# Softmax denominator of the attention kernel: fixed probability buffers, two paired key sums by DMA, and the PSUM, semaphore and engine schedule around them

A Trainium2 kernel in raw Bass, reviewed for correctness before it was run.

## The reference

~~~python
import numpy as np
import jax
import jax.numpy as jnp
def _softmax(x, axis=-1):
    return jax.nn.softmax(x, axis=axis)
def _gelu(x):
    return jax.nn.gelu(x, approximate=True)
def _silu(x):
    return jax.nn.silu(x)
def _sigmoid(x):
    return jax.nn.sigmoid(x)
def _layernorm(x, axis=-1, eps=1e-05):
    m = jnp.mean(x, axis=axis, keepdims=True)
    v = jnp.var(x, axis=axis, keepdims=True)
    return (x - m) / jnp.sqrt(v + eps)
def _scatter_add(tgt, idx, src, axis=0):
    return tgt.at[idx].add(src)
def _segment_sum(src, seg, n):
    return jax.ops.segment_sum(src, seg, n)
kernel_name = 'mk_cond_resid_d1_seqx_r2_f433bc'
def setup_inputs(seed: int=0):
    np.random.seed(seed)
    _w = jnp.asarray
    def _rec_inputs():
        import jax
        import jax.numpy as jnp
        _rk = jax.random.key(seed)
        x = 7.22e-05 + 1 * jax.random.normal(jax.random.fold_in(_rk, 1), (16, 512, 512), jnp.float32)
        _lenS = 512 - jax.random.randint(jax.random.fold_in(_rk, 7), (16,), 0, max(1, 512 // 4) + 1, jnp.int32)
        _lenS2 = 512 - jax.random.randint(jax.random.fold_in(_rk, 8), (16,), 0, max(1, 512 // 4) + 1, jnp.int32)
        cond_1024 = 0.00782532 + 1.00527 * jax.random.normal(jax.random.fold_in(_rk, 11), (16, 512), jnp.float32)
        return (x, cond_1024)
    x, cond_1024 = _rec_inputs()
    def _L0_cond_setup():
        import jax, jax.numpy as jnp
        import numpy as np
        EPS = 1e-06
        HEADS = 16
        def _layernorm(x, weight=None):
            mu = jnp.mean(x, axis=-1, keepdims=True)
            var = jnp.var(x, axis=-1, keepdims=True)
            y = (x - mu) / jnp.sqrt(var + EPS)
            return y if weight is None else y * weight
        def _apply_rope(x, position):
            e = x.shape[-1]
            t = x.shape[-2]
            x_rope, x_pass = (x[..., :e // 2], x[..., e // 2:])
            xr = x_rope.reshape(*x_rope.shape[:-1], -1, 2)
            pos = position[:t].reshape(1, 1, t, -1, 2)
            cos, sin = (pos[..., 0], pos[..., 1])
            x0, x1 = (xr[..., 0], xr[..., 1])
            rot = jnp.stack([x0 * cos - x1 * sin, x1 * cos + x0 * sin], axis=-1)
            rot = rot.reshape(*rot.shape[:-2], -1)
            return jnp.concatenate([rot.astype(x.dtype), x_pass], axis=-1)
        key = jax.random.key(seed)
        ks = jax.random.split(key, 8)
        B, T, D, TD = (8, 512, 512, 512)
        e = D // HEADS
        s = 0.02
        return {'x': jax.random.normal(ks[0], (B, T, D), jnp.float32), 'time': jax.random.normal(ks[1], (B, 1, TD), jnp.float32), 'position': jax.random.normal(ks[2], (T, e // 4, 2), jnp.float32), 'mod_w': jax.random.normal(ks[3], (TD, 3 * D), jnp.float32) * s, 'mod_b': jax.random.normal(ks[4], (3 * D,), jnp.float32) * s, 'w_qkv': jax.random.normal(ks[5], (D, 3 * D), jnp.float32) * s, 'w_out': jax.random.normal(ks[6], (D, D), jnp.float32) * s, 'q_norm_w': jnp.ones((e,), jnp.float32), 'k_norm_w': jnp.ones((e,), jnp.float32)}
    _L0_cond_all = _L0_cond_setup()
    _L0_cond_in = {k: v for k, v in _L0_cond_all.items() if k in ('position', 'mod_w', 'mod_b', 'w_qkv', 'w_out', 'q_norm_w', 'k_norm_w')}
    del _L0_cond_all
    return {'x': x, 'cond_1024': cond_1024, 'L0_cond_position': _L0_cond_in['position'], 'L0_cond_mod_w': _L0_cond_in['mod_w'], 'L0_cond_mod_b': _L0_cond_in['mod_b'], 'L0_cond_w_qkv': _L0_cond_in['w_qkv'], 'L0_cond_w_out': _L0_cond_in['w_out'], 'L0_cond_q_norm_w': _L0_cond_in['q_norm_w'], 'L0_cond_k_norm_w': _L0_cond_in['k_norm_w']}
def reference(x, cond_1024, L0_cond_position, L0_cond_mod_w, L0_cond_mod_b, L0_cond_w_qkv, L0_cond_w_out, L0_cond_q_norm_w, L0_cond_k_norm_w):
    import jax
    import jax.numpy as jnp
    def _L0_cond_ref(x, time, position, mod_w, mod_b, w_qkv, w_out, q_norm_w, k_norm_w):
        import jax, jax.numpy as jnp
        import numpy as np
        EPS = 1e-06
        HEADS = 16
        def _layernorm(x, weight=None):
            mu = jnp.mean(x, axis=-1, keepdims=True)
            var = jnp.var(x, axis=-1, keepdims=True)
            y = (x - mu) / jnp.sqrt(var + EPS)
            return y if weight is None else y * weight
        def _apply_rope(x, position):
            e = x.shape[-1]
            t = x.shape[-2]
            x_rope, x_pass = (x[..., :e // 2], x[..., e // 2:])
            xr = x_rope.reshape(*x_rope.shape[:-1], -1, 2)
            pos = position[:t].reshape(1, 1, t, -1, 2)
            cos, sin = (pos[..., 0], pos[..., 1])
            x0, x1 = (xr[..., 0], xr[..., 1])
            rot = jnp.stack([x0 * cos - x1 * sin, x1 * cos + x0 * sin], axis=-1)
            rot = rot.reshape(*rot.shape[:-2], -1)
            return jnp.concatenate([rot.astype(x.dtype), x_pass], axis=-1)
        B, T, D = x.shape
        H = HEADS
        e = D // H
        h = _layernorm(x)
        mod = jax.nn.silu(time) @ mod_w + mod_b
        shift, scale, gate = jnp.split(mod, 3, axis=-1)
        h = h * (scale + 1.0) + shift
        qkv = (h @ w_qkv).reshape(B, T, 3, H, e).transpose(2, 0, 3, 1, 4)
        q, k, v = (qkv[0], qkv[1], qkv[2])
        q = _apply_rope(_layernorm(q, q_norm_w), position)
        k = _apply_rope(_layernorm(k, k_norm_w), position)
        scores = jnp.einsum('bhqe,bhke->bhqk', q, k) / jnp.sqrt(jnp.asarray(e, q.dtype))
        attn = jax.nn.softmax(scores, axis=-1)
        o = jnp.einsum('bhqk,bhke->bhqe', attn, v)
        o = o.transpose(0, 2, 1, 3).reshape(B, T, D)
        return o @ w_out * gate
    x = x + _L0_cond_ref(x, cond_1024[:, None, :], L0_cond_position, L0_cond_mod_w, L0_cond_mod_b, L0_cond_w_qkv, L0_cond_w_out, L0_cond_q_norm_w, L0_cond_k_norm_w)
    return x
_drawn_inputs = setup_inputs
def setup_inputs(seed=0):
    import zlib
    import numpy as np
    out = dict(_drawn_inputs(seed))
    spreads = {'L0_cond_q_norm_w': (1.0, 0.6), 'L0_cond_k_norm_w': (1.0, 0.6)}
    factors = {'cond_1024': 2.747,
     'L0_cond_position': 4.199,
     'L0_cond_mod_w': 2.69,
     'L0_cond_mod_b': 8.0,
     'L0_cond_w_qkv': 2.695,
     'L0_cond_w_out': 2.688}
    for name, (base, spread) in spreads.items():
        noise = np.random.default_rng([zlib.crc32(name.encode()), seed]).standard_normal(out[name].shape)
        drawn = base * np.exp(spread * noise) if base else spread * noise
        out[name] = jnp.asarray(drawn.astype(out[name].dtype))
    for name, factor in factors.items():
        out[name] = (out[name] * factor).astype(out[name].dtype)
    return out
~~~

## The kernel before

This version passed the check below.

Parts that the change does not touch are left out, as marked.

~~~python
from contextlib import ExitStack
import concourse.bass as bass
from concourse import mybir
ALU = mybir.AluOpType
ACT = mybir.ActivationFunctionType
AX = mybir.AxisListType
F32 = mybir.dt.float32
F32R = mybir.dt.float32r
P = 128
NEWTON = 4
def cond_attention_kernel(nc, x, cond, position, mod_w, mod_b, w_qkv, w_out, q_norm_w, k_norm_w, out):
    NB, T, D = x.shape
    E = q_norm_w.shape[0]
    H = D // E
    TT = T // P
    DT = D // P
    HG = P // E
    NG = H // HG
    R = E // 2
    PAIRS = R // 2
    EPS = 1e-6
    SCALE = float(E) ** -0.5
    NT = NB * TT
    NS = NB * NG
    assert TT == 4 and DT == 4 and HG == 4 and NG == 4 and NT == NS
    LAST = NS - 1
    mod_rows = nc.dram_tensor("mod_rows", (NB, 3 * D), F32, kind="Internal").ap()
    x_t = x.rearrange("b (t p) d -> b t p d", p=P)
    out_t = out.rearrange("b (t p) d -> b t p d", p=P)
    def tile(n):
        return 0 <= n < NT
    def group(g):
        return 0 <= g < NS
    def sum_buffer(g):
        return 2 * (g % 2)
    def probs_buffer(g, t):
        return 1 if t % 2 else (sum_buffer(g) if t == 0 else 2 - sum_buffer(g))
    def raw_count(n, j):
        return 1 + n + 2 * j if n < 2 else 2 * n + j + 1
    with ExitStack() as ctx:
        def sb(name, shape, dt=F32):
            return ctx.enter_context(nc.sbuf_tensor(name, shape, dt))
        def sem(name):
            return ctx.enter_context(nc.semaphore(name))
        wqkv_hi = sb("wqkv_hi", [P, DT, 3 * D], F32R)
        wqkv_lo = sb("wqkv_lo", [P, DT, 3 * D], F32R)
# ... lines 47 to 82 left out
        SA = ctx.enter_context(nc.psum_tensor("SA", [P, 2, 512], F32))
        SM = ctx.enter_context(nc.psum_tensor("SM", [P, 2, 512], F32))
        MB = ctx.enter_context(nc.psum_tensor("MB", [P, 2, 512], F32))
        O = ctx.enter_context(nc.psum_tensor("O", [P, 512], F32))
        Y = ctx.enter_context(nc.psum_tensor("Y", [P, 512], F32))
        ld_mod = [sem("ld_shift"), sem("ld_scale"), sem("ld_mgate")]
        ld_w = [sem("ld_wq"), sem("ld_wk"), sem("ld_wv")]
        ld_modb = [sem("ld_b_shift"), sem("ld_b_scale"), sem("ld_b_gate")]
        ld_wout, ld_cond, ld_tables = sem("ld_wout"), sem("ld_cond"), sem("ld_tables")
        ld_x = [sem("ld_x0"), sem("ld_x1")]
        ld_first = [sem("ld_f0"), sem("ld_f1"), sem("ld_f2"), sem("ld_f3")]
        ld_res, st_y, ld_gate, ld_ss, ld_last = (
            sem("ld_res"), sem("st_y"), sem("ld_gate"), sem("ld_ss"), sem("ld_last"))
        st_mod, st_gate = sem("st_mod"), sem("st_gate")
        first_added, second_added, third_added = sem("first_added"), sem("second_added"), sem("third_added")
        xT_done, q_done, k_done, v_done, y_done = (
            sem("xT_done"), sem("q_done"), sem("k_done"), sem("v_done"), sem("y_done"))
        qkT_done, qm_done, cT_done, s_done, pv_step, ones_done = (
            sem("qkT_done"), sem("qm_done"), sem("cT_done"), sem("s_done"), sem("pv_step"), sem("ones_done"))
        siluT_done, mod_partial, mod_first, mod_product = (
            sem("siluT_done"), sem("mod_partial"), sem("mod_first"), sem("mod_product"))
        h_hi, squared, raw_out, v_out, o_out, qk_high = (
            sem("h_hi"), sem("squared"), sem("raw_out"), sem("v_out"), sem("o_out"), sem("qk_high"))
        cT_out, s_exp, sum_ln, sum_ready = sem("cT_out"), sem("s_exp"), sem("sum_ln"), sem("sum_ready")
        root_ln, root_guess, first_ln, first_guess = (
            sem("root_ln"), sem("root_guess"), sem("first_ln"), sem("first_guess"))
        w_high = [sem("wq_high"), sem("wk_high"), sem("wv_high")]
        cond_exp, mod_out, gate_out, wout_high = sem("cond_exp"), sem("mod_out"), sem("gate_out"), sem("wout_high")
        x_stats, ss_done, newton_step, x_norm, qk_norm = (
            sem("x_stats"), sem("ss_done"), sem("newton_step"), sem("x_norm"), sem("qk_norm"))
        x_scaled, h_lo, qk_low, max_out, o_scaled, y_gated = (
            sem("x_scaled"), sem("h_lo"), sem("qk_low"), sem("max_out"), sem("o_scaled"), sem("y_gated"))
        o_high, o_low, last_high, last_low, wout_low = (
            sem("o_high"), sem("o_low"), sem("last_high"), sem("last_low"), sem("wout_low"))
        ident_ready, silu_step, silu_ready, siluT_ready, sel_step, parts_out = (
            sem("ident_ready"), sem("silu_step"), sem("silu_ready"), sem("siluT_ready"), sem("sel_step"),
            sem("parts_out"))
        w_step, table_step, tables_ready, stats_set, last_added = (
            sem("w_step"), sem("table_step"), sem("tables_ready"), sem("stats_set"), sem("last_added"))
        w_centred = [sem("wq_centred"), sem("wk_centred")]
        first_stat, first_step = sem("first_stat"), sem("first_step")
        w_low = [sem("wq_low"), sem("wk_low"), sem("wv_low")]
# ... lines 125 to 149 left out
        def x_buffers(n):
            if n < 2:
                return tuple(a[:, 1, n, :].rearrange("p (c t) -> p c t", c=DT) for a in (qk_hi, qk_lo))
            return hT_hi[:, n % 2], hT_lo[:, n % 2]
        def head_rows(i):
            return slice(E * i, E * (i + 1))
        def qm_bank(i):
# ... lines 157 to 161 left out
        def _(sp):
# ... lines 163 to 186 left out
            def load_x(n):
                sp.wait_ge(xT_done, n - 3 if n < TT + 2 else n - 1)
                sp.dma_start(xin[:, n % 2, :], x_t[n // TT, n % TT]).then_inc(ld_x[n % 2], 16)
            def load_gate(b):
# ... lines 191 to 229 left out
            store(NT - 5)
            sp.wait_ge(qkT_done, 2 * NS)
            for t in range(TT):
                sp.dma_start(last_res[t], x_t[NB - 1, t]).then_inc(ld_last, 16)
# ... lines 234 to 239 left out
        def _(pe):
            def transpose_x(n):
# ... lines 242 to 245 left out
                if n - 6 >= 0:
                    pe.wait_ge(s_exp, 2 * (TT * (n - 6) + 1) + 2)
                for k in range(DT):
                    mm = pe.transpose(SA[:, 1, k * P:(k + 1) * P], x_rows(n)[:, k * P:(k + 1) * P], ident[:])
                mm.then_inc(xT_done, 1)
            def project(n, j, bank):
                x_hi, x_lo = x_buffers(n)
                cols = slice(j * D, (j + 1) * D)
# ... lines 254 to 263 left out
                for k in range(DT):
                    mm = pe.matmul(bank, x_hi[:, k, :], wqkv_lo[:, k, cols], start=False, stop=(k == DT - 1))
                mm.then_inc((q_done, k_done, v_done)[j], 1)
            def project_out(n, bank, first, last):
                for m in range(first, last):
                    g, (o, w) = m // 3, ((o_hi, wout_hi), (o_hi, wout_lo), (o_lo, wout_hi))[m % 3]
                    mm = pe.matmul(bank, o[:, g, :], w[:, g, :], start=(m == 0), stop=(m == 11))
                if last == 12:
                    mm.then_inc(y_done, 1)
            def project_last(t, first, last):
                bank = last_banks[t]
# ... lines 275 to 278 left out
                if last == NG:
                    mm.then_inc(y_done, 1)
            def transpose_qk(g, j):
                b, i = g // NG, g % NG
# ... lines 283 to 286 left out
                elif j == 0:
                    pe.wait_ge(max_out, 2 * TT * g)
                for t in range(TT):
                    mm = pe.transpose(MB[:, j, t * P:(t + 1) * P], rows[:, b % 2, t, j, i * P:(i + 1) * P], ident[:])
                mm.then_inc(qkT_done, 1)
            def scores_by_query(g, t):
                n = TT * g + t
                if t == 0:
                    pe.wait_ge(qk_low, 2 * g + 2)
                    if g == 0:
                        pe.wait_ge(mod_out, 4)
                if t == 1 and g >= 2:
                    pe.wait_ge(sum_ln, g - 1)
                if n > 0:
                    pe.wait_ge(max_out, 2 * n)
                if g > 0:
                    pe.wait_ge(s_exp, 2 * (n - TT) + 1)
                cols = slice(t * P, (t + 1) * P)
                for i in range(HG):
                    r = head_rows(i)
                    mm = pe.matmul(qm_bank(i), qk_hi[r, g % 2, 0, cols], qk_hi[r, g % 2, 1, :], start=True, stop=True)
                mm.then_inc(qm_done, 1)
            def transpose_c(g):
                pe.wait_ge(max_out, 2 * TT * (g + 1))
                if g > 0:
                    pe.wait_ge(s_exp, 2 * TT * g)
                for t in range(TT):
                    mm = pe.transpose(SA[:, 0, t * P:(t + 1) * P].bitcast(F32R), cst[:, t, :], ident_r[:])
                mm.then_inc(cT_done, 1)
            def scores_by_key(g, t):
                n = TT * g + t
# ... lines 318 to 322 left out
                if n > 0:
                    pe.wait_ge(s_exp, 2 * n)
                if group(g + 1) or t == 0:
                    pe.wait_ge(max_out, 2 * (n + TT - 1) + 1)
                if t == 2 and tile(g + 6):
                    pe.wait_ge(h_hi, g + 7)
# ... lines 329 to 336 left out
                for i in range(HG):
                    r = head_rows(i)
                    mm = pe.matmul(s_bank(i), ones_r[r, :], cT[r, :], start=False, stop=True)
                mm.then_inc(s_done, 1)
            def weigh_values(g, t):
                n = TT * g + t
                b = g // NG
                pe.wait_ge(s_exp, 2 * n + 2)
                pe.wait_ge(v_out, TT * b + t + 1)
                if t == 0:
                    if g > 0:
                        pe.wait_ge(o_out, g)
                    else:
                        pe.wait_ge(gate_out, 1)
                for i in range(HG):
                    h = HG * (g % NG) + i
                    mm = pe.matmul(O[head_rows(i), :], vals[:, b % 2, t, E * h:E * (h + 1)],
                                   probs[:, probs_buffer(g, t), i, :],
                                   start=(t == 0), stop=(t == TT - 1), skip_group_check=True)
                mm.then_inc(pv_step, 1)
            def add_over_keys(g, bank, buffers):
                for m, a in enumerate(buffers):
                    for i in range(HG):
                        mm = pe.matmul(bank[head_rows(i), :], ones_r[:, 0:E].bitcast(F32), probs[:, a, i, :],
                                       start=(m == 0), stop=(m == len(buffers) - 1), skip_group_check=True)
                mm.then_inc(ones_done, 1)
            pe.wait_ge(consts, 5)
            pe.wait_ge(silu_ready, 1)
            for c in range(DT):
                mm = pe.transpose(SA[:, 0, c * NB:(c + 1) * NB], silu_sb[:, c * P:(c + 1) * P], ident[0:NB, 0:NB])
            mm.then_inc(siluT_done, 1)
            def modulation_parts(j, bank):
                pe.wait_ge(ld_mod[j], 16)
                for c in range(DT):
                    mm = pe.matmul(bank[head_rows(c), :], siluT[:, c, :], modw_raw[j][:, c, :],
                                   start=True, stop=True, skip_group_check=True)
                mm.then_inc(mod_partial, 1)
            pe.wait_ge(siluT_ready, 1)
            modulation_parts(1, SM[:, 1, :])
            modulation_parts(0, SM[:, 0, :])
            pe.wait_ge(sel_step, 4)
            for j in (1, 0):
                pe.wait_ge(parts_out, 2 - j)
                pe.matmul(MB[:, j, :], sel_first, parts_sb[:, j, :], start=True, stop=True).then_inc(mod_first, 1)
            for j in (1, 0):
                pe.matmul(SM[0:NB, j, :], sel, parts_sb[:, j, :], start=True, stop=True).then_inc(mod_product, 1)
            transpose_x(0)
            project(0, 0, Y[:])
# ... lines 385 to 411 left out
            pe.wait_ge(parts_out, 3)
            pe.matmul(O[0:NB, :], sel, parts_sb[:, 2, :], start=True, stop=True).then_inc(mod_product, 1)
            transpose_qk(0, 0)
            transpose_qk(0, 1)
# ... lines 416 to 427 left out
            for s in range(LAST + 1):
# ... lines 429 to 436 left out
                    scores_by_query(s + 1, 0)
                if tile(s + 4):
                    if tile(s + 5):
                        pe.wait_ge(raw_out, raw_count(s + 5, 1))
                    else:
                        pe.wait_ge(y_gated, s - 5)
                    project(s + 4, 2, Y[:])
                scores_by_key(s, 1)
                if s > 0:
                    pe.wait_ge(third_added, 16 * s)
                    if group(s + 1):
                        pe.wait_ge(max_out, 2 * TT * (s + 1) + 2)
                    add_over_keys(s - 1, MB[:, 0, :], (sum_buffer(s - 1),))
                weigh_values(s, 0)
                if group(s + 1):
                    scores_by_query(s + 1, 1)
                n = s - 5
                if n >= 0:
                    if n == 0:
                        pe.wait_ge(wout_low, 1)
                    pe.wait_ge(o_low, n + 1)
                    if tile(s + 4):
# ... lines 459 to 475 left out
                    project(s + 6, 0, Y[:])
                if s == LAST:
                    pe.wait_ge(o_low, s - 3)
                    pe.wait_ge(y_gated, s - 4)
                    project_out(s - 4, Y[:], 0, 12)
                    pe.wait_ge(last_low, 2)
                    pe.wait_ge(max_out, 2 * TT * NS)
                    project_last(0, 0, 2)
                scores_by_key(s, 3)
                weigh_values(s, 2)
                if group(s + 1):
                    scores_by_query(s + 1, 3)
                if tile(s + 6):
                    pe.wait_ge(raw_out, raw_count(s + 6, 0))
                    project(s + 6, 1, Y[:])
                if s == LAST:
                    pe.wait_ge(sum_ln, s)
                    project_last(1, 0, 2)
                    pe.wait_ge(y_gated, s - 3)
                    project_last(2, 0, 2)
            pe.wait_ge(last_low, 3)
            for t in range(3):
                project_last(t, 2, 3)
            weigh_values(LAST, 3)
            pe.wait_ge(second_added, NS)
            add_over_keys(LAST, SM[:, 0, :], (sum_buffer(LAST), probs_buffer(LAST, 3)))
            project_last(3, 0, 3)
            pe.wait_ge(last_low, NG)
            for t in range(TT):
                project_last(t, 3, 4)
        @block.scalar
        def _(act):
            act.preload_act_table_set("natural_log_exp_and_others")
            act.wait_ge(ld_cond, 16)
            act.activation(silu_sb, cond_sb, ACT.Exp, scale=-1.0).then_inc(cond_exp, 1)
            def weight_high(j):
                act.activation(wqkv_hi[:, :, j * D:(j + 1) * D], w_raw[j], ACT.Copy).then_inc(w_high[j], 1)
            def x_high(n):
                act.wait_ge(xT_done, n + 1)
# ... lines 515 to 518 left out
            def guess_first_roots():
                act.wait_ge(stats_set, 2)
                act.wait_ge(first_stat, 2 * TT)
                act.activation(first_rstd[:], first_stats[:, :, 1], ACT.Ln, bias=eps[:]).then_inc(first_ln, 1)
                act.wait_ge(first_ln, 1)
                act.activation(first_rstd[:], first_rstd[:], ACT.Exp, scale=-0.5).then_inc(first_guess, 1)
            def guess_roots(n):
# ... lines 526 to 530 left out
                if n > 2:
                    act.wait_ge(qk_norm, n - 2)
                act.activation(ln_var[:], stats[:, 1:], ACT.Ln, bias=eps[:]).then_inc(root_ln, 1)
                act.wait_ge(root_ln, n - 1)
                act.activation(rstd[:], ln_var[:], ACT.Exp, scale=-0.5).then_inc(root_guess, 1)
            def move_qk(n, j, bank):
                b, t = n // TT, n % TT
                act.wait_ge((q_done, k_done)[j], n + 1)
                if t == 0 and j == 0:
                    if b > 1:
                        act.wait_ge(qkT_done, 2 * NG * (b - 1))
                    elif b == 1:
                        act.wait_ge(mod_partial, 2)
                act.activation(rows[:, b % 2, t, j, :], bank, ACT.Copy).then_inc(raw_out, 1)
            def square(n, j):
                act.wait_ge(raw_out, raw_count(n, j))
                if n > 0 or j > 0:
                    act.wait_ge(ss_done, 2 * n + j)
                act.activation(squares[:], rows[:, (n // TT) % 2, n % TT, j, :], ACT.Square, scale=SCALE
                               ).then_inc(squared, 1)
            def move_v(n, bank):
                b, t = n // TT, n % TT
                act.wait_ge(v_done, n + 1)
# ... lines 554 to 559 left out
                if b > 1:
                    act.wait_ge(pv_step, TT * (NG * (b - 2) + 3) + t + 1)
                act.activation(vals[:, b % 2, t, :], bank, ACT.Copy).then_inc(v_out, 1)
            def move_c(g):
                act.wait_ge(cT_done, g + 1)
                if g > 0:
                    act.wait_ge(s_done, TT * g)
                act.activation(cT[:], SA[:, 0, :], ACT.Copy).then_inc(cT_out, 1)
            def high_qk(g, j):
                act.wait_ge(qkT_done, 2 * g + j + 1)
                if g == 1:
                    act.wait_ge(v_done, 2)
                elif g > 1:
                    act.wait_ge(s_done, TT * (g - 1))
                act.activation(qk_hi[:, g % 2, j, :], MB[:, j, :], ACT.Copy).then_inc(qk_high, 1)
            def move_o(g):
                b = g // NG
                act.wait_ge(pv_step, TT * (g + 1))
                if g == 0:
                    act.wait_ge(st_gate, 16)
                if g == NG:
                    act.wait_ge(wout_low, 1)
                if b > 1:
                    act.wait_ge(o_low, TT * (b - 1))
                act.activation(oT[:, b % 2, g % NG, :], O[:], ACT.Copy).then_inc(o_out, 1)
            def output_high(n):
                b, cols = n // TT, slice((n % TT) * P, (n % TT + 1) * P)
                act.wait_ge(o_scaled, NG * (b + 1))
                if n > 0:
                    act.wait_ge(y_done, n)
                act.activation(o_hi[:], oT[:, b % 2, :, cols], ACT.Copy).then_inc(o_high, 1)
            def log_sums(g, bank):
                act.wait_ge(ones_done, g + 1)
                if g > 0:
                    act.wait_ge(o_scaled, g)
                else:
                    act.wait_ge(parts_out, 3)
                act.activation(sum_inv[:], bank, ACT.Ln).then_inc(sum_ln, 1)
            def inverse_sums(g):
                act.wait_ge(sum_ln, g + 1)
                act.activation(sum_inv[:], sum_inv[:], ACT.Exp, scale=-1.0).then_inc(sum_ready, 1)
            def key_exponentials(g, t, half):
                n = TT * g + t
                if half == 0:
                    act.wait_ge(s_done, n + 1)
                    if t == 0:
                        if g > 0:
                            act.wait_ge(pv_step, n - 1)
                            act.wait_ge(second_added, g)
                        else:
                            act.wait_ge(w_low[0], 1)
                            act.wait_ge(w_low[1], 1)
                    elif t == 1 and g > 0:
                        act.wait_ge(pv_step, n - 1)
                        act.wait_ge(third_added, 16 * g)
                    elif t == 2:
                        if g > 0:
                            act.wait_ge(ones_done, g)
                        else:
                            act.wait_ge(mod_partial, 3)
                    elif t == 3:
                        act.wait_ge(pv_step, n - 1)
                        act.wait_ge(first_added, 16 * (g + 1))
                a = probs_buffer(g, t)
                if half == 0:
                    act.activation(probs[:, a, 2:4, :], SM[:], ACT.Exp).then_inc(s_exp, 1)
                else:
                    act.activation(probs[:, a, 0:2, :], SA[:], ACT.Exp).then_inc(s_exp, 1)
            act.wait_ge(w_centred[0], 1)
            weight_high(0)
            for j in (1, 0):
                act.wait_ge(mod_first, 2 - j)
                act.activation(shift_scale[:, j, :], MB[:, j, :], ACT.Copy, bias=float(j)).then_inc(mod_out, 1)
            guess_first_roots()
            for j in (1, 0):
                act.wait_ge(mod_product, 2 - j)
                act.activation(mod_sb[:, j, :], SM[0:NB, j, :], ACT.Copy, bias=float(j)).then_inc(mod_out, 1)
            x_high(0)
            act.wait_ge(ld_w[2], 16)
# ... lines 639 to 671 left out
            act.wait_ge(mod_product, 3)
            act.activation(mod_sb[:, 2, :], O[0:NB, :], ACT.Copy).then_inc(gate_out, 1)
            high_qk(0, 0)
            high_qk(0, 1)
# ... lines 676 to 681 left out
            for s in range(LAST + 1):
# ... lines 683 to 688 left out
                key_exponentials(s, 0, 0)
                key_exponentials(s, 0, 1)
                if tile(s + 5):
                    square(s + 5, 1)
                if s > 0:
                    move_o(s - 1)
                if tile(s + 4):
                    move_v(s + 4, Y[:])
                key_exponentials(s, 1, 0)
                if s > 0:
                    log_sums(s - 1, MB[:, 0, :])
                key_exponentials(s, 1, 1)
                if s > 0:
                    inverse_sums(s - 1)
                if tile(s + 6):
                    x_high(s + 6)
                if tile(s + 5):
                    guess_roots(s + 7)
                key_exponentials(s, 2, 0)
                key_exponentials(s, 2, 1)
                if s == LAST:
                    output_high(s - 4)
                if s == 1:
                    act.wait_ge(ld_wout, 16)
                    act.activation(wout_hi[:], wout_raw, ACT.Copy).then_inc(wout_high, 1)
                if tile(s + 6):
                    move_qk(s + 6, 0, Y[:])
                key_exponentials(s, 3, 0)
                key_exponentials(s, 3, 1)
                if tile(s + 6):
                    square(s + 6, 0)
                if 0 <= s - 4 and s < LAST:
                    output_high(s - 4)
            log_sums(LAST, SM[:, 0, :])
            inverse_sums(LAST)
        @block.vector
        def _(dve):
            dve.wait_ge(consts, 5)
            dve.tensor_copy(ident_r[:], ident[:]).then_inc(ident_ready, 1)
            dve.memset(eps[:], EPS).then_inc(stats_set, 1)
            dve.memset(stats[:], 1.0).then_inc(stats_set, 1)
            dve.wait_ge(cond_exp, 1)
            dve.tensor_scalar(silu_sb, silu_sb, 1.0, None, ALU.add).then_inc(silu_step, 1)
            dve.wait_ge(silu_step, 1)
            dve.reciprocal(silu_sb, silu_sb).then_inc(silu_step, 1)
# ... lines 734 to 743 left out
            dve.tensor_copy(siluT.rearrange("p c (two b) -> p c two b", two=2),
                            SA[:, 0, 0:DT * NB].rearrange("p (c b) -> p c b", c=DT).unsqueeze(2)
                            .to_broadcast([P, DT, 2, NB])).then_inc(siluT_ready, 1)
            def modulation_sum(m, j, bank):
                dve.wait_ge(ld_modb[j], 16)
                dve.wait_ge(mod_partial, m + 1)
                dve.tensor_tensor(parts_sb[:, j, :], bank, bias_rows[j], ALU.add).then_inc(parts_out, 1)
            def first_statistics(n):
                dve.wait_ge(ld_first[n], 16)
# ... lines 753 to 785 left out
            def inverse_roots(n):
# ... lines 787 to 790 left out
                if n > 2:
                    dve.wait_ge(newton_step, done)
                dve.tensor_scalar(half_var[:], stats[:, 1:], EPS, -0.5, ALU.add, ALU.mult).then_inc(newton_step, 1)
                dve.wait_ge(root_guess, n - 1)
                dve.tensor_tensor(newton[:], rstd[:], rstd[:], ALU.mult).then_inc(newton_step, 1)
# ... lines 796 to 833 left out
            def maxima(g, t):
                n = TT * g + t
                dve.wait_ge(qm_done, n + 1)
                if t == 0 and g > 0:
                    dve.wait_ge(cT_done, g)
                heads = cst[:, t, :].rearrange("p (h e) -> p h e", e=E)
                for half, bank in enumerate((SM, MB)):
                    dve.tensor_reduce(heads[:, 2 * half:2 * half + 2, 0], bank[:], AX.X, ALU.max, negate=True
                                      ).then_inc(max_out, 1)
            def add_third_keys(g):
                to = probs[:, sum_buffer(g)].rearrange("p h n -> p (h n)")
                dve.wait_ge(s_exp, 2 * (TT * g + 2) + 2)
                dve.wait_ge(first_added, 16 * (g + 1))
                dve.tensor_tensor(to, to, probs[:, probs_buffer(g, 2)].rearrange("p h n -> p (h n)"), ALU.add
                                  ).then_inc(second_added, 1)
            def apply_gate(n, bank, to):
                dve.wait_ge(y_done, n + 1)
                if n % TT == 0:
                    dve.wait_ge(ld_gate, 16 * (n // TT + 1))
                if 0 < n < NT - TT:
                    dve.wait_ge(res_added, n)
                dve.tensor_tensor(to, bank, gate[:], ALU.mult).then_inc(y_gated, 1)
            def last_parts(g):
                dve.wait_ge(o_scaled, NS - NG + g + 1)
                if g == 0:
                    dve.wait_ge(v_done, NT)
                if g == 2:
                    dve.wait_ge(s_done, TT * (NS - 1))
                dve.tensor_copy(last_hi[g], oT[:, 1, g, :]).then_inc(last_high, 1)
                dve.wait_ge(last_high, g + 1)
                dve.tensor_tensor(last_lo[g], oT[:, 1, g, :], last_hi[g].bitcast(F32), ALU.subtract
                                  ).then_inc(last_low, 1)
            def weight_mean(j):
                dve.wait_ge(ld_w[j], 16)
                w = w_raw[j].rearrange("p c (h e) -> p c h e", e=E)
                dve.tensor_reduce(w_mean[:, j], w, AX.X, ALU.add).then_inc(w_step, 1)
                dve.wait_ge(w_step, 2 * j + 1)
                dve.tensor_scalar(w_mean[:, j], w_mean[:, j], 1.0 / E, None, ALU.mult).then_inc(w_step, 1)
# ... lines 872 to 955 left out
            for s in range(LAST + 1):
# ... lines 957 to 960 left out
                    aggregate_x(s + 7)
                if s > 0 and tile(s + 5):
                    square_sums(s + 5, 0)
                if group(s + 1):
                    low_qk(s + 1, 0)
                    low_qk(s + 1, 1)
                    maxima(s + 1, 0)
                if tile(s + 5):
                    square_sums(s + 5, 1)
                if group(s + 1):
                    maxima(s + 1, 1)
                if tile(s + 6):
                    x_low(s + 6)
                if s - 5 >= 0:
                    apply_gate(s - 5, Y[:], gated[:])
                if tile(s + 5):
                    inverse_roots(s + 7)
                    normalize_qk(s + 5)
                if group(s + 1):
                    maxima(s + 1, 2)
                add_third_keys(s)
                if s == 1:
                    dve.wait_ge(wout_high, 1)
                    dve.tensor_tensor(wout_lo[:], wout_raw, wout_hi[:].bitcast(F32), ALU.subtract
                                      ).then_inc(wout_low, 1)
                if group(s + 1):
                    maxima(s + 1, 3)
                if s == LAST:
                    last_parts(0)
                    last_parts(1)
                    last_parts(2)
                    apply_gate(s - 4, Y[:], gated[:])
            dve.wait_ge(sum_ready, NS)
            dve.wait_ge(pv_step, TT * NS)
            dve.tensor_tensor(oT[:, 1, NG - 1, :], O[:], sum_inv[:], ALU.mult).then_inc(o_scaled, 1)
            last_parts(NG - 1)
            dve.wait_ge(ld_last, 16 * TT)
            for t in range(TT):
                n = NT - TT + t
                apply_gate(n, last_banks[t], last_gated[t])
                dve.wait_ge(y_gated, n + 1)
                dve.tensor_tensor(last_res[t], last_res[t], last_gated[t], ALU.add).then_inc(last_added, 1)
        @block.gpsimd
        def _(pool):
            pool.memset(ident[:], 0.0).then_inc(consts, 1)
            for rows_of_bias in bias_rows:
                pool.memset(rows_of_bias, 0.0).then_inc(bias_set, 1)
            pool.memset(ones_r[:].bitcast(F32), 1.0).then_inc(consts, 1)
            pool.memset(cst[:].bitcast(F32), 0.0).then_inc(consts, 1)
            pool.wait_ge(consts, 3)
            pool.affine_select(out=ident[:], in_=ident[:], compare_op=ALU.not_equal, fill=1.0, base=0,
                               pattern=[[-1, P]], channel_multiplier=1).then_inc(consts, 2)
            def weight_low(j):
                pool.wait_ge(w_high[j], 1)
                cols = slice(j * D, (j + 1) * D)
                pool.tensor_tensor(wqkv_lo[:, :, cols], w_raw[j], wqkv_hi[:, :, cols].bitcast(F32), ALU.subtract
                                   ).then_inc(w_low[j], 1)
            def rotate(n, j):
                pool.wait_ge(qk_norm, n + 1)
                b, t = n // TT, n % TT
                m = 6 * n + 3 * j
# ... lines 1022 to 1024 left out
                if m > 0:
                    pool.wait_ge(rope_step, m)
                pool.tensor_tensor(pair_part[:].rearrange("p h (i two) -> p h i two", two=2), swapped,
                                   rope_pair[:, t, j, :].rearrange("p (i two) -> p i two", two=2)
                                   .unsqueeze(1).to_broadcast([P, H, PAIRS, 2]), ALU.mult
                                   ).then_inc(rope_step, 1)
                pool.wait_ge(rope_step, m + 1)
                pool.tensor_tensor(r, r, rope_same[:, t, j, :].unsqueeze(1).to_broadcast([P, H, E]),
                                   ALU.mult).then_inc(rope_step, 1)
                pool.wait_ge(rope_step, m + 2)
                pool.tensor_tensor(r[:, :, 0:R], r[:, :, 0:R], pair_part[:], ALU.add).then_inc(rope_step, 1)
            def add_residual(n):
                pool.wait_ge(y_gated, n + 1)
                pool.wait_ge(ld_res, 16 * (n + 1))
                pool.tensor_tensor(xres[:], xres[:], gated[:], ALU.add).then_inc(res_added, 1)
            def add_keys(g, t):
                pool.wait_ge(s_exp, 2 * (TT * g + t) + 2)
                if t == 1:
                    pool.wait_ge(pv_step, TT * g + 1)
                else:
                    pool.wait_ge(second_added, g + 1)
                pool.dma_start(probs[:, sum_buffer(g)].rearrange("p h n -> p (h n)"),
                               probs[:, probs_buffer(g, t)].rearrange("p h n -> p (h n)"), accum_op=ALU.add
                               ).then_inc(first_added if t == 1 else third_added, 16)
            def scale_o(g):
                o = oT[:, (g // NG) % 2, g % NG, :]
                pool.wait_ge(sum_ready, g + 1)
                pool.wait_ge(o_out, g + 1)
                pool.tensor_tensor(o, o, sum_inv[:], ALU.mult).then_inc(o_scaled, 1)
            def output_low(n):
                b, cols = n // TT, slice((n % TT) * P, (n % TT + 1) * P)
                pool.wait_ge(o_high, n + 1)
                pool.tensor_tensor(o_lo[:], oT[:, b % 2, :, cols], o_hi[:].bitcast(F32), ALU.subtract
                                   ).then_inc(o_low, 1)
            weight_low(0)
            weight_low(2)
            pool.wait_ge(tables_ready, 1)
            for n in range(5):
                rotate(n, 0)
                rotate(n, 1)
            for s in range(LAST + 1):
                add_keys(s, 1)
                if s > 0:
                    scale_o(s - 1)
                if s - 5 >= 0:
                    add_residual(s - 5)
                if tile(s + 5):
                    rotate(s + 5, 0)
                    rotate(s + 5, 1)
                if s < LAST:
                    add_keys(s, 3)
                if s - 4 >= 0:
                    output_low(s - 4)
            add_residual(LAST - 4)
_INS = ["x", "cond_1024", "L0_cond_position", "L0_cond_mod_w", "L0_cond_mod_b", "L0_cond_w_qkv",
        "L0_cond_w_out", "L0_cond_q_norm_w", "L0_cond_k_norm_w"]
def kernel(**inputs):
    import numpy as _np
    import concourse.bacc as _bacc
    from concourse import mybir as _mybir
# ... lines 1085 to 1087 left out
    for name in _INS:
        a = _np.ascontiguousarray(inputs[name])
        arrays[f"in_{name}_dram"] = a
        args.append(nc.dram_tensor(f"in_{name}_dram", a.shape, _mybir.dt.from_np(a.dtype),
                                   kind="ExternalInput").ap())
    shape = tuple(inputs["x"].shape)
    args.append(nc.dram_tensor("out_0_dram", shape, _mybir.dt.float32, kind="ExternalOutput").ap())
# ... lines 1095 to 1098 left out
~~~

## The change

The change takes the third key-tile addition off VectorE. Key tiles 0 and 1 of a group are summed by one accumulating DMA and tiles 2 and 3 by another, and TensorE reduces each pair over the keys with a ones matmul into `MB[:, 0, :]` (the last group's second pair into `SM[:, 0, :]`). ScalarE copies the first partial denominator into `sum_inv`, VectorE adds the second, and Ln and Exp follow as before. The probability buffers no longer alternate by group, so the buffer choice depends on `t` alone.

~~~diff
--- before.py
+++ after.py
@@ -30,12 +30,10 @@
     def tile(n):
         return 0 <= n < NT
     def group(g):
         return 0 <= g < NS
-    def sum_buffer(g):
-        return 2 * (g % 2)
-    def probs_buffer(g, t):
-        return 1 if t % 2 else (sum_buffer(g) if t == 0 else 2 - sum_buffer(g))
+    def probs_buffer(t):
+        return 1 if t % 2 else t
     def raw_count(n, j):
         return 1 + n + 2 * j if n < 2 else 2 * n + j + 1
     with ExitStack() as ctx:
         def sb(name, shape, dt=F32):
@@ -93,9 +91,9 @@
         ld_first = [sem("ld_f0"), sem("ld_f1"), sem("ld_f2"), sem("ld_f3")]
         ld_res, st_y, ld_gate, ld_ss, ld_last = (
             sem("ld_res"), sem("st_y"), sem("ld_gate"), sem("ld_ss"), sem("ld_last"))
         st_mod, st_gate = sem("st_mod"), sem("st_gate")
-        first_added, second_added, third_added = sem("first_added"), sem("second_added"), sem("third_added")
+        first_added, second_added = sem("first_added"), sem("second_added")
         xT_done, q_done, k_done, v_done, y_done = (
             sem("xT_done"), sem("q_done"), sem("k_done"), sem("v_done"), sem("y_done"))
         qkT_done, qm_done, cT_done, s_done, pv_step, ones_done = (
             sem("qkT_done"), sem("qm_done"), sem("cT_done"), sem("s_done"), sem("pv_step"), sem("ones_done"))
@@ -103,16 +101,18 @@
             sem("siluT_done"), sem("mod_partial"), sem("mod_first"), sem("mod_product"))
         h_hi, squared, raw_out, v_out, o_out, qk_high = (
             sem("h_hi"), sem("squared"), sem("raw_out"), sem("v_out"), sem("o_out"), sem("qk_high"))
         cT_out, s_exp, sum_ln, sum_ready = sem("cT_out"), sem("s_exp"), sem("sum_ln"), sem("sum_ready")
+        first_summed = sem("first_summed")
         root_ln, root_guess, first_ln, first_guess = (
             sem("root_ln"), sem("root_guess"), sem("first_ln"), sem("first_guess"))
         w_high = [sem("wq_high"), sem("wk_high"), sem("wv_high")]
         cond_exp, mod_out, gate_out, wout_high = sem("cond_exp"), sem("mod_out"), sem("gate_out"), sem("wout_high")
         x_stats, ss_done, newton_step, x_norm, qk_norm = (
             sem("x_stats"), sem("ss_done"), sem("newton_step"), sem("x_norm"), sem("qk_norm"))
         x_scaled, h_lo, qk_low, max_out, o_scaled, y_gated = (
             sem("x_scaled"), sem("h_lo"), sem("qk_low"), sem("max_out"), sem("o_scaled"), sem("y_gated"))
+        sum_added = sem("sum_added")
         o_high, o_low, last_high, last_low, wout_low = (
             sem("o_high"), sem("o_low"), sem("last_high"), sem("last_low"), sem("wout_low"))
         ident_ready, silu_step, silu_ready, siluT_ready, sel_step, parts_out = (
             sem("ident_ready"), sem("silu_step"), sem("silu_ready"), sem("siluT_ready"), sem("sel_step"),
@@ -295,9 +295,11 @@
                     pe.wait_ge(qk_low, 2 * g + 2)
                     if g == 0:
                         pe.wait_ge(mod_out, 4)
                 if t == 1 and g >= 2:
-                    pe.wait_ge(sum_ln, g - 1)
+                    pe.wait_ge(sum_added, g - 1)
+                if t == 3 and g >= 1:
+                    pe.wait_ge(first_summed, g)
                 if n > 0:
                     pe.wait_ge(max_out, 2 * n)
                 if g > 0:
                     pe.wait_ge(s_exp, 2 * (n - TT) + 1)
@@ -350,16 +352,16 @@
                         pe.wait_ge(gate_out, 1)
                 for i in range(HG):
                     h = HG * (g % NG) + i
                     mm = pe.matmul(O[head_rows(i), :], vals[:, b % 2, t, E * h:E * (h + 1)],
-                                   probs[:, probs_buffer(g, t), i, :],
+                                   probs[:, probs_buffer(t), i, :],
                                    start=(t == 0), stop=(t == TT - 1), skip_group_check=True)
                 mm.then_inc(pv_step, 1)
-            def add_over_keys(g, bank, buffers):
-                for m, a in enumerate(buffers):
-                    for i in range(HG):
-                        mm = pe.matmul(bank[head_rows(i), :], ones_r[:, 0:E].bitcast(F32), probs[:, a, i, :],
-                                       start=(m == 0), stop=(m == len(buffers) - 1), skip_group_check=True)
+            def add_over_keys(g, t, bank):
+                pe.wait_ge(first_added if t == 0 else second_added, 16 * (g + 1))
+                for i in range(HG):
+                    mm = pe.matmul(bank[head_rows(i), :], ones_r[:, 0:E].bitcast(F32), probs[:, t, i, :],
+                                   start=True, stop=True, skip_group_check=True)
                 mm.then_inc(ones_done, 1)
             pe.wait_ge(consts, 5)
             pe.wait_ge(silu_ready, 1)
             for c in range(DT):
@@ -442,12 +444,11 @@
                         pe.wait_ge(y_gated, s - 5)
                     project(s + 4, 2, Y[:])
                 scores_by_key(s, 1)
                 if s > 0:
-                    pe.wait_ge(third_added, 16 * s)
                     if group(s + 1):
                         pe.wait_ge(max_out, 2 * TT * (s + 1) + 2)
-                    add_over_keys(s - 1, MB[:, 0, :], (sum_buffer(s - 1),))
+                    add_over_keys(s - 1, 2, MB[:, 0, :])
                 weigh_values(s, 0)
                 if group(s + 1):
                     scores_by_query(s + 1, 1)
                 n = s - 5
@@ -481,25 +482,27 @@
                     pe.wait_ge(last_low, 2)
                     pe.wait_ge(max_out, 2 * TT * NS)
                     project_last(0, 0, 2)
                 scores_by_key(s, 3)
+                if group(s + 1):
+                    pe.wait_ge(max_out, 2 * TT * (s + 1) + 6)
+                add_over_keys(s, 0, MB[:, 0, :])
                 weigh_values(s, 2)
                 if group(s + 1):
                     scores_by_query(s + 1, 3)
                 if tile(s + 6):
                     pe.wait_ge(raw_out, raw_count(s + 6, 0))
                     project(s + 6, 1, Y[:])
                 if s == LAST:
-                    pe.wait_ge(sum_ln, s)
+                    pe.wait_ge(first_summed, NS)
                     project_last(1, 0, 2)
                     pe.wait_ge(y_gated, s - 3)
                     project_last(2, 0, 2)
             pe.wait_ge(last_low, 3)
             for t in range(3):
                 project_last(t, 2, 3)
             weigh_values(LAST, 3)
-            pe.wait_ge(second_added, NS)
-            add_over_keys(LAST, SM[:, 0, :], (sum_buffer(LAST), probs_buffer(LAST, 3)))
+            add_over_keys(LAST, 2, SM[:, 0, :])
             project_last(3, 0, 3)
             pe.wait_ge(last_low, NG)
             for t in range(TT):
                 project_last(t, 3, 4)
@@ -587,15 +590,18 @@
                 act.wait_ge(o_scaled, NG * (b + 1))
                 if n > 0:
                     act.wait_ge(y_done, n)
                 act.activation(o_hi[:], oT[:, b % 2, :, cols], ACT.Copy).then_inc(o_high, 1)
-            def log_sums(g, bank):
-                act.wait_ge(ones_done, g + 1)
+            def move_first_sum(g):
+                act.wait_ge(ones_done, 2 * g + 1)
                 if g > 0:
                     act.wait_ge(o_scaled, g)
                 else:
                     act.wait_ge(parts_out, 3)
-                act.activation(sum_inv[:], bank, ACT.Ln).then_inc(sum_ln, 1)
+                act.activation(sum_inv[:], MB[:, 0, :], ACT.Copy).then_inc(first_summed, 1)
+            def log_sums(g):
+                act.wait_ge(sum_added, g + 1)
+                act.activation(sum_inv[:], sum_inv[:], ACT.Ln).then_inc(sum_ln, 1)
             def inverse_sums(g):
                 act.wait_ge(sum_ln, g + 1)
                 act.activation(sum_inv[:], sum_inv[:], ACT.Exp, scale=-1.0).then_inc(sum_ready, 1)
             def key_exponentials(g, t, half):
@@ -603,25 +609,24 @@
                 if half == 0:
                     act.wait_ge(s_done, n + 1)
                     if t == 0:
                         if g > 0:
-                            act.wait_ge(pv_step, n - 1)
-                            act.wait_ge(second_added, g)
+                            act.wait_ge(ones_done, 2 * g - 1)
                         else:
                             act.wait_ge(w_low[0], 1)
                             act.wait_ge(w_low[1], 1)
                     elif t == 1 and g > 0:
                         act.wait_ge(pv_step, n - 1)
-                        act.wait_ge(third_added, 16 * g)
+                        act.wait_ge(second_added, 16 * g)
                     elif t == 2:
                         if g > 0:
-                            act.wait_ge(ones_done, g)
+                            act.wait_ge(ones_done, 2 * g)
                         else:
                             act.wait_ge(mod_partial, 3)
                     elif t == 3:
                         act.wait_ge(pv_step, n - 1)
                         act.wait_ge(first_added, 16 * (g + 1))
-                a = probs_buffer(g, t)
+                a = probs_buffer(t)
                 if half == 0:
                     act.activation(probs[:, a, 2:4, :], SM[:], ACT.Exp).then_inc(s_exp, 1)
                 else:
                     act.activation(probs[:, a, 0:2, :], SA[:], ACT.Exp).then_inc(s_exp, 1)
@@ -694,12 +699,11 @@
                     move_o(s - 1)
                 if tile(s + 4):
                     move_v(s + 4, Y[:])
                 key_exponentials(s, 1, 0)
-                if s > 0:
-                    log_sums(s - 1, MB[:, 0, :])
                 key_exponentials(s, 1, 1)
                 if s > 0:
+                    log_sums(s - 1)
                     inverse_sums(s - 1)
                 if tile(s + 6):
                     x_high(s + 6)
                 if tile(s + 5):
@@ -713,14 +717,15 @@
                     act.activation(wout_hi[:], wout_raw, ACT.Copy).then_inc(wout_high, 1)
                 if tile(s + 6):
                     move_qk(s + 6, 0, Y[:])
                 key_exponentials(s, 3, 0)
+                move_first_sum(s)
                 key_exponentials(s, 3, 1)
                 if tile(s + 6):
                     square(s + 6, 0)
                 if 0 <= s - 4 and s < LAST:
                     output_high(s - 4)
-            log_sums(LAST, SM[:, 0, :])
+            log_sums(LAST)
             inverse_sums(LAST)
         @block.vector
         def _(dve):
             dve.wait_ge(consts, 5)
@@ -839,14 +844,12 @@
                 heads = cst[:, t, :].rearrange("p (h e) -> p h e", e=E)
                 for half, bank in enumerate((SM, MB)):
                     dve.tensor_reduce(heads[:, 2 * half:2 * half + 2, 0], bank[:], AX.X, ALU.max, negate=True
                                       ).then_inc(max_out, 1)
-            def add_third_keys(g):
-                to = probs[:, sum_buffer(g)].rearrange("p h n -> p (h n)")
-                dve.wait_ge(s_exp, 2 * (TT * g + 2) + 2)
-                dve.wait_ge(first_added, 16 * (g + 1))
-                dve.tensor_tensor(to, to, probs[:, probs_buffer(g, 2)].rearrange("p h n -> p (h n)"), ALU.add
-                                  ).then_inc(second_added, 1)
+            def add_sums(g, bank):
+                dve.wait_ge(ones_done, 2 * g + 2)
+                dve.wait_ge(first_summed, g + 1)
+                dve.tensor_tensor(sum_inv[:], sum_inv[:], bank, ALU.add).then_inc(sum_added, 1)
             def apply_gate(n, bank, to):
                 dve.wait_ge(y_done, n + 1)
                 if n % TT == 0:
                     dve.wait_ge(ld_gate, 16 * (n // TT + 1))
@@ -966,8 +969,10 @@
                     low_qk(s + 1, 1)
                     maxima(s + 1, 0)
                 if tile(s + 5):
                     square_sums(s + 5, 1)
+                if s > 0:
+                    add_sums(s - 1, MB[:, 0, :])
                 if group(s + 1):
                     maxima(s + 1, 1)
                 if tile(s + 6):
                     x_low(s + 6)
@@ -977,9 +982,8 @@
                     inverse_roots(s + 7)
                     normalize_qk(s + 5)
                 if group(s + 1):
                     maxima(s + 1, 2)
-                add_third_keys(s)
                 if s == 1:
                     dve.wait_ge(wout_high, 1)
                     dve.tensor_tensor(wout_lo[:], wout_raw, wout_hi[:].bitcast(F32), ALU.subtract
                                       ).then_inc(wout_low, 1)
@@ -989,8 +993,9 @@
                     last_parts(0)
                     last_parts(1)
                     last_parts(2)
                     apply_gate(s - 4, Y[:], gated[:])
+            add_sums(LAST, SM[:, 0, :])
             dve.wait_ge(sum_ready, NS)
             dve.wait_ge(pv_step, TT * NS)
             dve.tensor_tensor(oT[:, 1, NG - 1, :], O[:], sum_inv[:], ALU.mult).then_inc(o_scaled, 1)
             last_parts(NG - 1)
@@ -1038,15 +1043,12 @@
                 pool.wait_ge(ld_res, 16 * (n + 1))
                 pool.tensor_tensor(xres[:], xres[:], gated[:], ALU.add).then_inc(res_added, 1)
             def add_keys(g, t):
                 pool.wait_ge(s_exp, 2 * (TT * g + t) + 2)
-                if t == 1:
-                    pool.wait_ge(pv_step, TT * g + 1)
-                else:
-                    pool.wait_ge(second_added, g + 1)
-                pool.dma_start(probs[:, sum_buffer(g)].rearrange("p h n -> p (h n)"),
-                               probs[:, probs_buffer(g, t)].rearrange("p h n -> p (h n)"), accum_op=ALU.add
-                               ).then_inc(first_added if t == 1 else third_added, 16)
+                pool.wait_ge(pv_step, TT * g + t)
+                pool.dma_start(probs[:, probs_buffer(t - 1)].rearrange("p h n -> p (h n)"),
+                               probs[:, probs_buffer(t)].rearrange("p h n -> p (h n)"), accum_op=ALU.add
+                               ).then_inc(first_added if t == 1 else second_added, 16)
             def scale_o(g):
                 o = oT[:, (g // NG) % 2, g % NG, :]
                 pool.wait_ge(sum_ready, g + 1)
                 pool.wait_ge(o_out, g + 1)
@@ -1070,10 +1072,9 @@
                     add_residual(s - 5)
                 if tile(s + 5):
                     rotate(s + 5, 0)
                     rotate(s + 5, 1)
-                if s < LAST:
-                    add_keys(s, 3)
+                add_keys(s, 3)
                 if s - 4 >= 0:
                     output_low(s - 4)
             add_residual(LAST - 4)
 _INS = ["x", "cond_1024", "L0_cond_position", "L0_cond_mod_w", "L0_cond_mod_b", "L0_cond_w_qkv",
~~~

## The check

The check is the build for the chip, then a run in the instruction-level simulator with its race detector on. The run must end, and the outputs must be finite and agree with the reference within bounds. The ways it can end:

A. it passes
B. a data race: two accesses to the same memory (SBUF, PSUM or DRAM) that nothing orders, a PSUM bank conflict among them
C. a semaphore race: a wait that different increments can meet, or an increment or clear that is not ordered with a wait and can change what the wait sees
D. deadlock or hang: instructions wait on each other for ever, whether the build finds the cycle, the simulator stops, or the run times out
E. NaN or inf turns up in an output or on the way
F. wrong values: finite, but they differ from the reference by more than the check allows
G. a read of memory that was never written or still holds another tile's data, or an access out of bounds
H. the build refuses the kernel: no space, an operand or instruction that the hardware rules do not allow, or a check of the builder such as low-precision accumulation
I. the chip stops the program with an error

## The review, before the run

The input is (16, 512, 512), so NB = 16, NT = NS = 64 and LAST = 63.

**Probability buffers.** Each reuse is ordered.
- Buffer 0 is rewritten by `key_exponentials(g, 0)` after `ones_done >= 2g-1`. The PE order is (0,0), (0,2), (1,0), …, so `add_over_keys(g,0)` makes the count 2g+1 and `add_over_keys(g,2)` makes it 2g+2. The value 2g-1 is therefore the last reader of buffer 0.
- Buffer 2 waits for `2 * g`, which is `add_over_keys(g-1, 2)`.
- Buffer 1 waits for `second_added` at t = 1 and `first_added` at t = 3, each with `pv_step`.
- The accumulating DMA writes buffer t-1 only after `pool.wait_ge(pv_step, TT * g + t)`, which is `weigh_values(g, t-1)`.
- The start-up waits (`w_low`, `mod_partial`) still cover buffers 0, 1 and 2 in group 0.

**Bank `MB[:, 0, :]`.**
- The second sum is read by `add_sums`, and `scores_by_query(g, 1)` waits for `sum_added >= g-1`.
- The first sum is read by `move_first_sum`, and `scores_by_query(g, 3)` waits for `first_summed >= g`.
- Both sums wait for the preceding maxima (`+2` and `+6`).
- On trip 63 there is no `scores_by_query`. The second write is still ordered: `scores_by_key(63, 3)` waits for `s_exp` of tile 2, which ScalarE produces after `log_sums(62)` waited on `sum_added`.
- The final sum in `SM[:, 0, :]` follows `weigh_values(63, 3)`, which waits for the exponentials that read SM.

**`sum_inv`.** The chain is `o_scaled`, `first_summed`, `sum_added`, `sum_ln`, `sum_ready`. Each has one increment per group and a matching wait.

**DMA semaphores.** Each accumulate has landed before the next one on the same semaphore is issued, because an exponential in between waits for it.

**Numerics and operands.** The denominator is the same sum in another order. `add_sums` takes one PSUM input. Nothing is read unwritten.

**Ordinary trips.** The new waits can all be met. Pool reaches `add_keys(s, 3)` late in trip s. PE needs `second_added` for group s only in trip s+1. The `o_low` that PE needs in trip s, at `pe.wait_ge(o_low, n + 1)` with n = s-5, comes from Pool's trip s-1.

**Last trip.** This place deserves the least trust. Before the change Pool skipped the tile-3 add there (`if s < LAST:`). Now `add_keys(s, 3)` runs on every trip, ahead of `output_low(s - 4)` in Pool's in-order stream. PE has a special case on that trip:

`if s == LAST:` `pe.wait_ge(o_low, s - 3)` … `project_out(s - 4, Y[:], 0, 12)` … and only then `scores_by_key(s, 3)`.

With s = 63:
1. PE waits for `o_low >= 60`. `output_low(n)` is the only increment and runs with n = s-4 from s = 4 on, so the count is 59 after trip 62. The 60th is `output_low(59)`, in Pool's trip 63.
2. Pool is stopped before it in `add_keys(63, 3)`, on `s_exp >= 2*(252+3)+2 = 512`. The `pv_step >= 255` wait behind it is no better, since that is `weigh_values(63, 2)`.
3. The 511th and 512th `s_exp` come from `key_exponentials(63, 3, 0/1)`. ScalarE is held there on `s_done >= 256`.
4. The 256th `s_done` is `scores_by_key(63, 3)`, which PE issues after the wait in step 1.

So PE waits for Pool, Pool for ScalarE, and ScalarE for PE. Nothing else increments `o_low`, `s_exp` or `s_done`. ScalarE already hoists `output_high(s - 4)` above the tile-3 exponentials on the last trip for this PE order, but Pool's matching `output_low` has no such hoist. Trips 0 to 62 complete, so the stop comes near the end of the run. No ordering fault was found before that point.

Chances: A 3%, B 2%, C 1%, D 92%, E 0%, F 1%, G 0%, H 1%, I 0%.

Forecast: D.

## The result

The version deadlocked.

~~~text
DeadlockException: Deadlock detected!
simulate(): machine quiescent with 5 timeline(s) still parked — deadlock:
  core 0 I-14592: parked on SemWait { wait: SyncWait { sync_type: semaphore, id: 177, ant_name: Some("o_low"), wait_mode: sem_ge_imm, wait_value: Some(60), wait_reg: None }, receive_overhead_ns: 12 }
  core 0 I-18721: parked on SemWait { wait: SyncWait { sync_type: semaphore, id: 135, ant_name: Some("s_done"), wait_mode: sem_ge_imm, wait_value: Some(256), wait_reg: None }, receive_overhead_ns: 4 }
  core 0 I-22273: parked on SemWait { wait: SyncWait { sync_type: semaphore, id: 131, ant_name: Some("y_done"), wait_mode: sem_ge_imm, wait_value: Some(60), wait_reg: None }, receive_overhead_ns: 11 }
  core 0 I-24081: parked on SemWait { wait: SyncWait { sync_type: semaphore, id: 149, ant_name: Some("s_exp"), wait_mode: sem_ge_imm, wait_value: Some(512), wait_reg: None }, receive_overhead_ns: 8 }
  core 0 I-495: parked on SemWait { wait: SyncWait { sync_type: semaphore, id: 202, ant_name: Some("res_added"), wait_mode: sem_ge_imm, wait_value: Some(60), wait_reg: None }, receive_overhead_ns: 0 }
  Core 0: PE waits for PL, PL waits for ACT, ACT waits for PE.
  Core 0: PE is stuck at I-14592 (EventSemaphore, just before kernel.py:270): o_low (Sem177) is 59 and must be >= 60. PL I-24084 (TensorTensor, kernel.py:1059) would add 1, but comes 2 instructions after I-24081, where PL is stuck.
  Core 0: PL is stuck at I-24081 (EventSemaphore, just before kernel.py:1048): s_exp (Sem149) is 510 and must be >= 512. ACT I-18722 (Activation, kernel.py:630) would add 1, but comes 1 instruction after I-18721, where ACT is stuck; 1 more instruction would add to it.
  Core 0: ACT is stuck at I-18721 (EventSemaphore, just before kernel.py:630): s_done (Sem135) is 255 and must be >= 256. PE I-14629 (Matmult, kernel.py:341) would add 1, but comes 35 instructions after I-14592, where PE is stuck.
  Core 0: SP is stuck at I-495 (DMACopy, kernel.py:206): res_added (Sem202) is 59 and must be >= 60. PL I-24087 (TensorTensor, kernel.py:1044) would add 1, but comes 4 instructions after I-24081, where PL is stuck.
  Core 0: DVE is stuck at I-22273 (EventSemaphore, just before kernel.py:858): y_done (Sem131) is 59 and must be >= 60. PE I-14604 (Matmult, kernel.py:270) would add 1, but comes 12 instructions after I-14592, where PE is stuck; 4 more instructions would add to it.
~~~

## The repair

A later version passed the same check. Against the failing version:

~~~diff
--- before.py
+++ after.py
@@ -1067,21 +1067,23 @@
             for s in range(LAST + 1):
                 add_keys(s, 1)
                 if s > 0:
                     scale_o(s - 1)
                 if s - 5 >= 0:
                     add_residual(s - 5)
                 if tile(s + 5):
                     rotate(s + 5, 0)
                     rotate(s + 5, 1)
-                add_keys(s, 3)
+                if s < LAST:
+                    add_keys(s, 3)
                 if s - 4 >= 0:
                     output_low(s - 4)
+            add_keys(LAST, 3)
             add_residual(LAST - 4)
 _INS = ["x", "cond_1024", "L0_cond_position", "L0_cond_mod_w", "L0_cond_mod_b", "L0_cond_w_qkv",
         "L0_cond_w_out", "L0_cond_q_norm_w", "L0_cond_k_norm_w"]
 def kernel(**inputs):
     import numpy as _np
     import concourse.bacc as _bacc
     from concourse import mybir as _mybir
     from concourse.bass_utils import run_bass_kernel_spmd as _run
     nc = _bacc.Bacc("TRN2", target_bir_lowering=False, num_devices=1)
~~~

## Why

The fault is the place of one statement in Pool's loop. The change removed the guard from `if s < LAST:` / `add_keys(s, 3)`. The last trip now issues that add, and it stands before `output_low(s - 4)`.

With NS = 64, the last trip is s = 63. The three streams, in code order:

- **PE:** `pe.wait_ge(o_low, s - 3)`, which is 60, then `project_out(s - 4, Y[:], 0, 12)`, then `scores_by_key(s, 3)`.
- **ScalarE:** both tile-2 exponentials, then `output_high(s - 4)`, then `key_exponentials(s, 3, 0)`.
- **Pool:** `add_keys(s, 1)`, `scale_o(s - 1)`, `add_residual(s - 5)`, then `add_keys(s, 3)`, then `output_low(s - 4)`. The rotations are skipped because `tile(s + 5)` is false.

The counts then give the message:

1. `output_low` starts at s = 4 and adds one per trip, so `o_low` is 59 after trip 62. PE needs 60. The next increment is `output_low(59)` in Pool's trip 63.
2. Pool is held before it in `add_keys(63, 3)`, on `pool.wait_ge(s_exp, 2 * (TT * g + t) + 2)`, which is 512. ScalarE adds two per key tile, and the 255 tiles before the last one give 510.
3. ScalarE is held before the missing two on `act.wait_ge(s_done, n + 1)`, with n = 255, so it needs 256. The count is 255.
4. The 256th `s_done` comes from `scores_by_key(63, 3)`, which stands after PE's wait in step 1.

The tool reports the same loop: "PE waits for PL, PL waits for ACT, ACT waits for PE." The other two parked engines follow from it. DVE waits for `y_done` at 60, which `project_out(59, ...)` behind PE's wait would supply. SP waits for `res_added` at 60, which the closing `add_residual(LAST - 4)` on Pool would supply.

Earlier trips do not close the loop. In trip s, PE's `pe.wait_ge(o_low, n + 1)` has n = s - 5, and Pool supplied that value in trip s - 1. In the code shown, only the last trip asks for an `o_low` value that Pool makes in the same trip, and asks for it before the tile-3 scores.

The repair has two parts. `if s < LAST:` keeps the add out of trip 63, so Pool reaches `output_low(59)`. That instruction needs `o_high` at 60, which ScalarE gives through `output_high(59)`, ahead of its tile-3 wait. PE then passes, issues `scores_by_key(63, 3)`, and the exponentials follow.

`add_keys(LAST, 3)` after the loop restores the add. It is needed because `add_over_keys(LAST, 2, SM[:, 0, :])` waits for `second_added` at 16 * 64. With the guard alone, PE would stop at that wait (not run).

The repair cures the fault. It drops no wait and no work; it moves one statement behind the one that PE depends on, and the repaired version passed.

The fixed probability buffers, the two partial sums, `move_first_sum`, `add_sums` and the new PE waits are unchanged by the repair, which passed with them, so none of them stops the kernel by itself. The evidence does not settle whether calling `output_low` before `add_keys(s, 3)` on every trip would also pass, nor whether `add_residual(LAST - 4)` could precede the final add. Neither was run.

## On a chip

Yes, the kernel would hang on a chip: the three waits depend on one another through the order of the instruction streams, so timing cannot free them. This rests on the code and on the Trainium skill's page "Debugging Trainium Hangs", which lists an unsatisfiable set of semaphore waits as a cause of kernel hangs; such a run would end in an execution timeout. No chip run is shown.

## The review in hindsight

The review named the cause and the letter. The step that decided it was to treat the last trip apart from the others: "Now `add_keys(s, 3)` runs on every trip, ahead of `output_low(s - 4)` in Pool's in-order stream." It then set this against PE's special case, `pe.wait_ge(o_low, s - 3)`, which stands before `scores_by_key(s, 3)`.

Its numbers match the tool's: `o_low` at 59 against 60, `s_exp` short of 512, `s_done` short of 256. It also showed why the ordinary trips are free, since the `o_low` that PE needs there comes from Pool's previous trip.

A useful second clue was that ScalarE already runs `output_high(s - 4)` before the tile-3 exponentials when `s == LAST`. That hoist shows that the last trip needs output tile 59 before key tile 3, and Pool's stream no longer respected it.

The review did not mention DVE and SP, which also stop, but these only wait on the loop. There is no real flaw.

## What to carry to other kernels

When a guard such as `if s < LAST:` is removed from an engine's loop, trace the last trip on every engine, with each stream in code order. The statement may be needed there and still stand in the wrong place, because everything behind it on that engine now waits for it too. Look for tail cases on other engines, here `if s == LAST:` on PE, that need a value in the same trip which ordinary trips take from the trip before. Write down the semaphore value that each wait needs and the increment that supplies it, and check that this increment does not stand behind a wait that leads back to the waiter.
